# A change to a kernel

A Trainium2 kernel in raw Bass. Each change is traced through the code before it is run; then its result is given, and at the end why.

## The inputs

From the reference program:

~~~python
kernel_name = 'mk_dlrm_tower_d1_rec_r8_01dc1e'
~~~

The reference program's inputs, by name, type and shape:

~~~text
dense_ctx: float32 [1024, 16]
ids: int32 [1024, 32]
tbl_0: float32 [125000, 16]
tbl_1: float32 [1250, 16]
tbl_2: float32 [1000, 16]
tbl_3: float32 [125000, 16]
tbl_4: float32 [125000, 16]
tbl_5: float32 [1250, 16]
tbl_6: float32 [12500, 16]
tbl_7: float32 [1250, 16]
tbl_8: float32 [1000, 16]
tbl_9: float32 [1000, 16]
tbl_10: float32 [1250, 16]
tbl_11: float32 [125000, 16]
tbl_12: float32 [1250, 16]
tbl_13: float32 [12500, 16]
tbl_14: float32 [1250, 16]
tbl_15: float32 [1250, 16]
tbl_16: float32 [1000, 16]
tbl_17: float32 [1000, 16]
tbl_18: float32 [12500, 16]
tbl_19: float32 [125000, 16]
tbl_20: float32 [125000, 16]
tbl_21: float32 [1250, 16]
tbl_22: float32 [125000, 16]
tbl_23: float32 [125000, 16]
tbl_24: float32 [12500, 16]
tbl_25: float32 [125000, 16]
tbl_26: float32 [125000, 16]
tbl_27: float32 [125000, 16]
tbl_28: float32 [12500, 16]
tbl_29: float32 [125000, 16]
tbl_30: float32 [12500, 16]
tbl_31: float32 [1000, 16]
W_top1: float32 [272, 512]
b_top1: float32 [512]
W_top2: float32 [512, 256]
b_top2: float32 [256]
W_top3: float32 [256, 1]
L0_rec_W0: float32 [128, 1024]
L0_rec_b0: float32 [128]
L0_rec_W1: float32 [128, 2048]
L0_rec_b1: float32 [128]
L0_rec_W2: float32 [128, 2048]
L0_rec_b2: float32 [128]
~~~

## The kernel

This version passes the check below. Parts that the changes do not touch are left out, as marked.

~~~python
from contextlib import ExitStack
import concourse.bass as bass
from concourse import mybir
ALU = mybir.AluOpType
AXIS = mybir.AxisListType
ACT = mybir.ActivationFunctionType
F32 = mybir.dt.float32
F32R = mybir.dt.float32r
I32 = mybir.dt.int32
U32 = mybir.dt.uint32
P = 128
FIELDS = 32
EMBED = 16
HALF = 64
QUAD = 4
COLS = QUAD * P
TILES_PER_BLOCK = EMBED // QUAD
ITEM = 2
GROUP = 4
CHUNKS = FIELDS * HALF // P
GROUPS = CHUNKS // GROUP
ITEMS = CHUNKS // ITEM
XROWS = FIELDS + FIELDS // 2
# ... lines 24 to 29 left out
TOP1, TOP2 = 512, 256
def number(t):
    return TILES_PER_BLOCK * t[0] + t[1]
# ... lines 33 to 36 left out
TAIL = (0, -1)
SLOT = [(1, 0), (1, 1), (2, 0), (1, 2), (2, 1), (1, 3), (0, 0), (2, 2), TAIL, (1, 4), (0, 1),
        (2, 3), (1, 5), (2, 4), (1, 6), (2, 5), (1, 7), (2, 6), (2, 7)]
EARLY = {-1: [TAIL, (0, 0), (0, 1)],
         0: [(1, 0), (1, 1), (0, 0), (1, 2), TAIL, (1, 3), (0, 1), (1, 4), (1, 5), (1, 6), (1, 7)]}
TURN_AFTER = {-1: (0, 1), 0: (1, 4)}
START = 2
WHOLE, BY_POOL, BY_DVE = range(3)
SPLIT = (BY_POOL, BY_DVE)
# ... lines 46 to 54 left out
def kind_of(item, last):
    if item[0] < 2 or item == WHOLE2:
        return WHOLE
    return BY_DVE if last and item in LAST_BY_DVE else BY_POOL
# ... lines 59 to 66 left out
def of_kind(items, kind, last=False):
    return [x for x in items if x != TAIL and kind_of(x, last) == kind]
class Plan:
    def __init__(self, tiles):
        self.tiles = tiles
        self.steady = [len(of_kind(SLOT, kind)) for kind in (WHOLE, *SPLIT)]
        assert all(TILES_PER_BLOCK * n % ring == 0 for n, ring in zip(self.steady, RING))
    def items(self, s):
        return slot_items(number(s), self.tiles) if isinstance(s[0], int) else SLOT
    def is_last(self, s):
        return isinstance(s[0], int) and number(s) == self.tiles
    def kind(self, s, item):
        return kind_of(item, self.is_last(s))
    def before(self, kind, n):
        return sum(len(of_kind(slot_items(m, self.tiles), kind)) for m in range(-1, n))
    def rank(self, s, item):
        return of_kind(self.items(s), self.kind(s, item), self.is_last(s)).index(item)
    def entry(self, s, item):
        kind = self.kind(s, item)
        if isinstance(s[0], int):
            return self.before(kind, number(s)) + self.rank(s, item)
        return TILES_PER_BLOCK * self.steady[kind] * s[0] + self.before(kind, s[1]) + self.rank(s, item)
    def place(self, s, item, ring):
        kind = self.kind(s, item)
        if isinstance(s[0], int):
            return self.entry(s, item) % ring[kind]
        return (self.before(kind, s[1]) + self.rank(s, item)) % ring[kind]
def dlrm_tower(nc, dense_ctx, ids, tables, w_top1, b_top1, w_top2, b_top2, w_top3,
# ... lines 95 to 97 left out
    TILES = BLOCKS * TILES_PER_BLOCK
    assert len(tables) == FIELDS
    plan = Plan(TILES)
    LAST0, LAST1, LAST2 = (0, GROUP // ITEM - 1), (1, ITEMS - 1), (2, ITEMS - 1)
    with ExitStack() as ctx:
        def sb(name, shape, dt=F32):
            return ctx.enter_context(nc.sbuf_tensor(name, shape, dt))
        def sb_at(name, shape, dt=F32):
            size = BYTES
            for n in shape[1:]:
                size *= n
            tensor = sb(name, shape, dt)
            return tensor, nc.sbuf_base - size
        def over(name, shape, dt, address):
            return nc.alloc_sbuf_tensor_at(name, shape, dt, offset=address)
        def ps(name, shape):
            return ctx.enter_context(nc.psum_tensor(name, shape, F32))
        def sem(name):
            return ctx.enter_context(nc.semaphore(name))
# ... lines 117 to 124 left out
        wt_dense_parts = sb("wt_dense_parts", [P, TOP1], F32R)
        ident = sb("ident", [P, P])
        bias0 = sb("bias0", [P, 1])
        bias1 = sb("bias1", [P, 1])
        bias_kept = sb("bias_kept", [P, 1])
        bias_last = sb("bias_last", [P, 1])
        neg_last = sb("neg_last", [P, 1])
        last_tiles = sb("last_tiles", [P, 1])
        bt1 = sb("bt1", [P, TOP1 // P])
        bt2 = sb("bt2", [P, TOP2 // P])
        ids_sb = sb("ids_sb", [P, BLOCKS, FIELDS], I32)
        ids_now = sb("ids_now", [P, FIELDS], I32)
        emb, emb_at = sb_at("emb", [P, FIELDS, EMBED])
        looked_up = sb("looked_up", [P, FIELDS, EMBED])
# ... lines 139 to 145 stand in the diff
        tail_high, tail_high_at = sb_at("tail_high", [P, COLS], F32R)
        tail_parts, tail_parts_at = sb_at("tail_parts", [P, COLS], F32R)
        high = [None] + [[sb(f"high{kind}{r}", [P, ITEM, COLS], F32R) for r in range(RING[kind])]
                         for kind in SPLIT]
        unsplit, low = [None], [None]
        for kind in SPLIT:
            unsplit.append([])
            low.append([])
            for r in range(RING[kind]):
                raw, raw_at = sb_at(f"unsplit{kind}{r}", [P, ITEM, COLS])
                unsplit[kind].append(raw)
                low[kind].append(over(f"low{kind}{r}", [P, ITEM, COLS], F32R, raw_at))
        kept = [sb(f"kept{p}", [P, COLS]) for p in range(KEPT)]
        acc_kept = sb("acc_kept", [P, COLS])
        acc_last = sb("acc_last", [P, COLS])
        z_kept, z_kept_at = sb_at("z_kept", [P, batch])
# ... lines 162 to 168 stand in the diff
        wt1_high = over("wt1_high", WT, F32R, shifted_at + 2 * TOP1 * BYTES)
        wt2 = over("wt2", WT, F32, emb_at)
        wt2_low = over("wt2_low", WT, F32R, emb_at)
        wt2_high = over("wt2_high", WT, F32R, four_times_at)
        hidden1 = over("hidden1", [P, 2 * TOP1 // P, TOP1], F32, spread_at[0])
        hidden1_low = over("hidden1_low", [P, 2 * TOP1 // P, TOP1], F32R, spread_at[0])
        hidden1_high = over("hidden1_high", [P, 2 * TOP1 // P, TOP1], F32R, spread_at[0] + 2 * TOP1 // P * TOP1 * BYTES)
        y0 = ps("y0", [P, COLS])
        y1 = ps("y1", [P, COLS])
        y2 = [ps(f"y2_{p}", [P, COLS]) for p in range(2)]
        h0 = [ps(f"h0_{p}", [P, COLS]) for p in range(2)]
        h1 = ps("h1", [P, COLS])
        xT = ps("xT", [P, COLS])
        prep = [bank[:, :].rearrange("p (a b) -> p a b", b=P) for bank in y2]
        s_ids = sem("s_ids")
        s_w0 = sem("s_w0")
        s_w1 = sem("s_w1")
        s_w2 = sem("s_w2")
        s_ordered = sem("s_ordered")
        s_dense = sem("s_dense")
        s_biases = sem("s_biases")
        s_wt1 = sem("s_wt1")
        s_wt2 = sem("s_wt2")
        s_top_b = sem("s_top_b")
        s_ones = sem("s_ones")
        s_zero = sem("s_zero")
        s_ident = sem("s_ident")
        s_neg = sem("s_neg")
        s_sym = sem("s_sym")
        s_turned = sem("s_turned")
        s_stored = sem("s_stored")
        s_w_high = sem("s_w_high")
        s_tail_w = sem("s_tail_w")
        s_clear = sem("s_clear")
        s_denseT = sem("s_denseT")
        s_dense_high = sem("s_dense_high")
        s_dense_parts = sem("s_dense_parts")
        s_now = sem("s_now")
        s_block = sem("s_block")
        s_looked = sem("s_looked")
        s_emb = sem("s_emb")
        s_four = sem("s_four")
        s_xT = sem("s_xT")
        s_xrows = sem("s_xrows")
        s_xcols = sem("s_xcols")
        s_unwrapped = sem("s_unwrapped")
        s_rotated = sem("s_rotated")
# ... lines 216 to 228 stand in the diff
        s_h0 = sem("s_h0")
        s_h1 = sem("s_h1")
        s_kept0 = sem("s_kept0")
        s_kept1 = sem("s_kept1")
        s_sum_kept = sem("s_sum_kept")
        s_sum2 = sem("s_sum2")
        s_z = sem("s_z")
        s_top_high = sem("s_top_high")
        s_top_low = sem("s_top_low")
        s_hidden_low = sem("s_hidden_low")
        s_top = sem("s_top")
        s_relu = sem("s_relu")
        s_row = sem("s_row")
        s_out = sem("s_out")
        flat = lambda ap: ap.rearrange("p a b -> p (a b)")
        w1_raw = flat(spread[0][:, 0:6, :])
        w2_raw = flat(spread[0][:, 6:12, :])
        w0_raw = flat(spread[0][:, 12:14, :])
        w0_wide = flat(spread[1][:, 9:13, :])
        w0_dist = flat(spread[0][:, 14:16, :])
        w_turned = [flat(prod[r][:, :, :]) for r in range(4)]
        dense_wide = flat(spread[1][:, 0:2, :]).rearrange("p (n c) -> p n c", c=P)
# ... lines 251 to 259 stand in the diff
                     (2, 0, 0): xT, (2, 0, 1): y0, (2, 1, 0): xT, (2, 1, 1): y0,
                     (3, 0, 0): y2[0], (3, 1, 0): y2[1]}
        PREP_GROUPS = 2 + 2 * GROUPS
        block = ctx.enter_context(nc.Block())
        @block.sync
        def _(sp):
            sp.dma_start(ids_sb[:, :, :], ids.rearrange("(n p) f -> p n f", p=P)).then_inc(s_ids, 16)
            sp.dma_start(w0_raw, w0[:, :]).then_inc(s_w0, 16)
            ALL, MORE = FIELDS * HALF, (CHUNKS + WRAP - FIELDS) * HALF
            for to, of in ((slice(0, ALL), slice(0, ALL)), (slice(ALL, ALL + MORE), slice(0, MORE))):
                sp.dma_start(w1_raw[0:HALF, to], w1[HALF:P, of]).then_inc(s_w1, 16)
                sp.dma_start(w1_raw[HALF:P, to], w1[0:HALF, of]).then_inc(s_w1, 16)
            for to, of in ((slice(0, ALL), slice(0, ALL)), (slice(ALL, ALL + MORE), slice(0, MORE))):
                sp.dma_start(w2_raw[:, to], w2[:, of]).then_inc(s_w2, 16)
            for to, of in ((bias0[HALF:P, :], b0[HALF:P]), (bias1[0:HALF, :], b1[HALF:P]),
                           (bias_kept[0:HALF, :], b0[0:HALF]), (bias_kept[HALF:P, :], b1[0:HALF]),
                           (bias_last[:, :], b2)):
                sp.dma_start(to, of.rearrange("(p a) -> p a", a=1)).then_inc(s_biases, 16)
            def store_x(t):
                sp.wait_ge(s_xrows, number(t) + 1)
                sp.dma_start(xcols[number(t)], xrows[:, :]).then_inc(s_xcols, 16)
            def load_shifted(t):
                x = xcols[number(t)]
# ... lines 283 to 294 stand in the diff
                if not (isinstance(t[0], int) and number(t) < 2):
                    item = (2, GROUP // ITEM * (g + 1) - 1)
                    sp.wait_ge(s_made[plan.kind(after(t, -1), item)], plan.entry(after(t, -1), item) + 1)
                sp.dma_start(spread[k % 2][:, GROUP * g:GROUP * (g + 1), :],
                             bass.AP(x.tensor, x.offset + GROUP * g * COLS,
                                     [[2 * COLS, P // RUN], [0, RUN], [1, GROUP * COLS]])
                             ).then_inc(s_spread[k % 2][g], 16)
            def load_factors(t):
                store_x(t)
                load_shifted(t)
                load_spread(after(t, -1), GROUPS - 1)
                for g in range(GROUPS - 1):
                    load_spread(t, g)
            sp.wait_ge(s_clear, 2)
            for a in range(P // COPY):
                lanes = slice(COPY * a, COPY * a + DENSE)
                sp.dma_start(dense_wide[:, :, lanes], dense_ctx.rearrange("(n p) c -> p n c", p=P)).then_inc(s_dense, 16)
                sp.dma_start(wt_dense[lanes, :], w_top1[2 * P:2 * P + DENSE, :]).then_inc(s_dense, 16)
            sp.dma_start(wt3[:, :], w_top3.rearrange("(c p) n -> p (c n)", p=P), allow_slow_non_contiguous=True).then_inc(s_top_b, 16)
            sp.dma_start(bt1[:, :], b_top1.rearrange("(c p) -> p c", p=P), allow_slow_non_contiguous=True).then_inc(s_top_b, 16)
            sp.dma_start(bt2[:, :], b_top2.rearrange("(c p) -> p c", p=P), allow_slow_non_contiguous=True).then_inc(s_top_b, 16)
            sp.wait_ge(s_stored, PREP_GROUPS)
            store_x((0, 0))
            sp.wait_ge(s_xcols, 16)
# ... lines 319 to 322 left out
            sp.wait_ge(s_dense_parts, 1)
            sp.wait_ge(s_first, 2 * len(FIRST_ORDER))
            sp.wait_ge(s_xcols, 16 * 2)
# ... lines 326 to 333 left out
            with sp.Fori(0, BLOCKS - 1) as i:
# ... lines 335 to 338 left out
            sp.wait_ge(s_made[WHOLE], plan.entry((BLOCKS - 1, TILES_PER_BLOCK - 2), LAST0) + 1)
            sp.dma_start(wt1[:, :].rearrange("p (c n) -> p c n", n=TOP1),
                         w_top1[0:2 * P, :].rearrange("(c p) n -> p c n", p=P)).then_inc(s_wt1, 16)
            sp.wait_ge(s_four, TILES)
            sp.dma_start(wt2[:, :].rearrange("p (c n) -> p c n", n=TOP2),
                         w_top2.rearrange("(c p) n -> p c n", p=P)).then_inc(s_wt2, 16)
            for n in range(2):
                sp.wait_ge(s_row, n + 1)
                sp.dma_start(out.rearrange("b a -> a b")[:, TOP1 * n:TOP1 * (n + 1)],
                             y_rows[n][0:1, :]).then_inc(s_out, 16)
            sp.wait_ge(s_out, 32)
        @block.gpsimd
        def _(pool):
            pool.memset(ident[:, :], 0.0).then_inc(s_ones, 1)
            pool.wait_ge(s_ones, 1)
            pool.affine_select(out=ident[:, :], in_=ident[:, :], compare_op=ALU.not_equal, fill=1.0,
                               base=0, pattern=[[-1, P]], channel_multiplier=1).then_inc(s_ident, 1)
            pool.memset(tail_high[:, :].bitcast(F32), 0.0).then_inc(s_zero, 1)
            pool.wait_ge(s_ids, 16)
            def next_ids(b):
                pool.tensor_copy(ids_now[:, :], ids_sb[:, bass.ds(b, 1), :]).then_inc(s_now, 1)
                pool.wait_ge(s_now, b + 1)
                pool.sem_inc(s_block, 1)
            def begin(b):
                pool.wait_ge(s_looked, 16 * FIELDS * b)
                pool.wait_ge(s_emb, b)
                next_ids(b)
            def look_up(f):
                pool.indirect_dma_start(
                    out=looked_up[:, f, :], out_offset=None, in_=tables[f][:, :],
                    in_offset=bass.IndirectOffsetOnAxis(ap=ids_now[:, f:f + 1].bitcast(U32), axis=0),
                ).then_inc(s_looked, 16)
            def split_low(s, item):
                e, kind = plan.entry(s, item), BY_POOL
                pool.wait_ge(s_high[kind], e + 1)
                r = plan.place(s, item, RING)
                pool.tensor_tensor(low[kind][r][:, :, :], unsplit[kind][r][:, :, :],
                                   high[kind][r][:, :, :].bitcast(F32), ALU.subtract).then_inc(s_low[kind], 1)
            def split_tail(s):
                pool.wait_ge(s_tail_high, number(s) + 2)
                pool.wait_ge(s_tail_used, number(s) + 1)
                pool.tensor_tensor(tail_parts[:, :], tail[:, :], tail_high[:, :].bitcast(F32),
                                   ALU.subtract).then_inc(s_tail_low, 1)
            def slot(s):
                quarter = (s[1] + 2) % TILES_PER_BLOCK
                b = s[0] + (s[1] + 2) // TILES_PER_BLOCK + 1
                left = list(range(FIELDS // TILES_PER_BLOCK)) if not isinstance(b, int) or b < BLOCKS else []
                items = plan.items(s)
                mine = of_kind(items, BY_POOL, plan.is_last(s))
                def look_up_some(count):
                    for _ in range(count):
                        if left:
                            look_up(FIELDS // TILES_PER_BLOCK * quarter + left.pop(0))
                look_up_some(LOOKUPS_FIRST[quarter > 0])
                for n, item in enumerate(mine):
                    split_low(s, item)
                    if TAIL in items and item == (2, 2):
# ... lines 396 to 421 left out
        def _(pe):
# ... lines 423 to 428 left out
            def turn_dense():
                pe.wait_ge(s_dense, 16 * 2 * P // COPY)
                for b in range(BLOCKS):
                    last = pe.transpose((y0, y1)[b // GROUP][:, P * (b % GROUP):P * (b % GROUP + 1)], dense_wide[:, b, :],
# ... lines 433 to 435 left out
            pe.wait_ge(s_sym, 10)
            turn(0, GROUP, P, lambda c: w0_dist[:, P * c:P * (c + 1)])
            turn(1, 1, P, lambda c: w0_dist[:, P * GROUP:P * (GROUP + 1)])
            for g in range(2 * GROUPS):
                if g == GROUPS:
                    turn_dense()
                pe.wait_ge(s_ordered, g // 2 + 1)
                if g >= GROUPS:
                    for _ in range(IDLE_TURNS):
                        pe.transpose(xT[:, 0:P], ident[:, :], ident[:, :])
                turn(2 + g, GROUP, P, lambda c: w_turned[g // 2][:, P * (GROUP * (g % 2) + c):P * (GROUP * (g % 2) + c + 1)])
            pe.wait_ge(s_stored, PREP_GROUPS)
            with pe.Fori(0, IDLE_LOOPS):
                for _ in range(IDLE_TURNS):
                    pe.transpose(xT[:, 0:P], ident[:, :], ident[:, :])
            def turn_x(t):
                pe.wait_ge(s_four, number(t) + 1)
# ... lines 453 to 458 stand in the diff
                last.then_inc(s_xT, 1)
            def accumulator(s, layer):
                return y2[(s[1] - 1) % 2] if layer == 2 else (y0, y1)[layer]
            def begin_layer(s, layer):
                if layer == 0:
                    pe.wait_ge(s_kept0, number(s) + 1)
                elif layer == 1:
                    pe.wait_ge(s_kept1, number(s))
                elif not isinstance(s[0], int) or number(s) >= 2:
                    pe.wait_ge(s_sum2, number(s) - 2 + 1)
            def multiply(s, item):
# ... lines 470 to 473 left out
                e, kind = plan.entry(s, item), plan.kind(s, item)
                if kind == WHOLE:
                    z = prod[plan.place(s, item, RING)]
# ... lines 477 to 479 left out
                        last = pe.matmul(y[:, :], w, z[:, c, :], start=(n == 0 and c == 0),
                                         stop=(item in (LAST0, LAST1) and c == ITEM - 1))
                    last.then_inc(s_used[kind], 1)
                else:
                    z = high[kind][plan.place(s, item, RING)]
                    pe.wait_ge(s_high[kind], e + 1)
                    for c in range(ITEM):
                        for w in (w2T_high, w2T_low):
                            pe.matmul(y[:, :], w[:, ITEM * n + c, :], z[:, c, :],
                                      start=(n == 0 and c == 0 and w is w2T_high), stop=False)
            def multiply_low(s, item):
                layer, n = item
                if item == TAIL:
                    pe.wait_ge(s_tail_low, number(s) + 2)
                    pe.matmul(y0[:, :], w0T_tail[:, :], tail_parts[:, :], start=False, stop=False).then_inc(s_tail_used, 1)
                    return
                kind = plan.kind(s, item)
                z = low[kind][plan.place(s, item, RING)]
                pe.wait_ge(s_low[kind], plan.entry(s, item) + 1)
                for c in range(ITEM):
                    last = pe.matmul(accumulator(s, layer)[:, :], w2T_high[:, ITEM * n + c, :],
                                     z[:, c, :], start=False, stop=(item == LAST2 and c == ITEM - 1))
                last.then_inc(s_used[kind], 1)
            def slot(s, between={}):
                items = plan.items(s)
                nxt = after(s, 2)
                turn_after = (2, 4) if (2, 4) in items else TURN_AFTER.get(number(s))
                waiting = None
                for item in items:
                    if item != TAIL:
# ... lines 510 to 512 left out
                    waiting = item if item == TAIL or plan.kind(s, item) != WHOLE else None
                    if item in between:
                        first_unit(between[item])
                    if item == turn_after and (not isinstance(s[0], int) or number(nxt) < TILES):
# ... lines 517 to 519 left out
                        turn_x(nxt)
                if waiting:
                    multiply_low(s, waiting)
            turn_x((0, 0))
            pe.wait_ge(s_dense_parts, 1)
            def turn_rotated(t, n, c):
                pe.wait_ge(s_rotated, len(FIRST_ORDER) * t + n + 1)
                for e in range(QUAD):
                    last = pe.transpose(first_shifted[t][c][:, P * e:P * (e + 1)], rotated[t][c][:, P * e:P * (e + 1)],
                                        ident[:, :])
                last.then_inc(s_first, 1)
            for n, c in enumerate(FIRST_ORDER):
# ... lines 532 to 538 stand in the diff
            with pe.Fori(0, BLOCKS - 1) as i:
                for k in range(START, START + TILES_PER_BLOCK):
                    slot((i, k))
            def three_passes(y, w_high, w_low, z_high, z_low, start=False, stop=False):
                pe.matmul(y, w_high, z_high, start=start, stop=False)
                pe.matmul(y, w_low, z_high, start=False, stop=False)
                return pe.matmul(y, w_high, z_low, start=False, stop=stop)
            def top1(unit, col):
                _, n, m = unit
                rows = slice(TOP1 * n, TOP1 * (n + 1))
                cols = slice(TOP1 * col + P * m, TOP1 * col + P * (m + 1))
                return three_passes(unit_bank[unit][:, :], wt1_high[:, cols], wt1_low[:, cols],
                                    z_high[n][col][:, :], z_low[col][:, rows], stop=(col == 1))
            def top1_dense(unit):
                _, n, m = unit
                pe.matmul(unit_bank[unit][:, :], wt_dense_parts[:, P * m:P * (m + 1)],
                          dense_parts[:, TOP1 * n:TOP1 * (n + 1)], start=True, stop=False)
            def top2(unit):
                _, n, m = unit
                pe.wait_ge(s_hidden_low, TOP1 // P * (n + 1))
# ... lines 559 to 561 left out
                for c in range(TOP1 // P):
                    cols = slice(TOP2 * c + P * m, TOP2 * c + P * (m + 1))
                    of = TOP1 // P * n + c
                    last = three_passes(unit_bank[unit][:, :], wt2_high[:, cols], wt2_low[:, cols],
                                        hidden1_high[:, of, :], hidden1_low[:, of, :],
                                        start=(c == 0), stop=(c == TOP1 // P - 1))
                last.then_inc(s_top, 1)
            def top3(unit):
                _, n, _ = unit
# ... lines 571 to 588 left out
            pe.wait_ge(s_made[plan.kind((BLOCKS - 1, TILES_PER_BLOCK), LAST2)],
                       plan.entry((BLOCKS - 1, TILES_PER_BLOCK), LAST2) + 1)
# ... lines 591 to 607 left out
        @block.scalar
        def _(act):
            TOP_HIGH_AFTER = {(TILES - 1, (2, 2)): (0, 1), (TILES - 1, (2, 3)): (2,), (TILES - 1, (2, 4)): (3,),
                              (TILES, (2, 4)): (4,)}
            RELU_AFTER = {(TILES, (2, 3)): (1, 0, 0), (TILES, (2, 5)): (1, 0, 1), (TILES, (2, 7)): (1, 0, 2)}
            for r, (raw, s_w, landed) in enumerate(((w1_raw, s_w1, 64), (w1_raw, s_w1, 64), (w2_raw, s_w2, 32), (w2_raw, s_w2, 32))):
                act.wait_ge(s_w, landed)
                for half in range(2):
                    first = (2 * GROUP * (r % 2) + CHUNKS * half) * HALF
                    last = act.copy(w_turned[r].rearrange("p (c h i j) -> p h c i j", h=2, i=HALF // RUN, j=RUN)[:, half],
                                    bass.AP(raw.tensor, raw.offset + first,
                                            [list(raw.ap[0]), [HALF, 2 * GROUP], [2 * HALF + RUN, HALF // RUN], [1, RUN]]))
                last.then_inc(s_ordered, 1)
            act.wait_ge(s_biases, 5 * 16)
            act.wait_ge(s_zero, 1)
            act.wait_ge(s_denseT, 1)
            for n, bank in enumerate((y0, y1)):
                act.copy(dense_parts[:, TOP1 * n:TOP1 * (n + 1)], bank[:, :])
            act.wait_ge(s_dense, 16 * 2 * P // COPY)
            act.copy(wt_dense_parts[:, :], wt_dense).then_inc(s_dense_high, 1)
            def take_rows(t):
                b = t[0] + t[1] // TILES_PER_BLOCK
                act.wait_ge(s_looked, 16 * FIELDS * (b + 1))
                act.copy(emb[:, :, :], looked_up[:, :, :]).then_inc(s_emb, 1)
            def repeat_fields(t):
                q = t[1] % TILES_PER_BLOCK
                act.wait_ge(s_emb, t[0] + t[1] // TILES_PER_BLOCK + 1)
                act.wait_ge(s_xT, number(t))
                act.copy(four_times[:, :, :, :],
                         emb[:, :, QUAD * q:QUAD * (q + 1)].rearrange("p f e -> p e f").unsqueeze(2).to_broadcast(
                             [P, QUAD, GROUP, FIELDS])).then_inc(s_four, 1)
            def take_x(t):
# ... lines 640 to 645 stand in the diff
                    last = act.activation(h[to, :], y[lanes, :], ACT.Relu, bias=bias[lanes, :])
                last.then_inc(s_h, 1)
            def keep(t, y, half, s_kept):
                lanes = slice(half * HALF, half * HALF + HALF)
                act.activation(kept[t[1] % KEPT][lanes, :], y[lanes, :], ACT.Relu,
                               bias=bias_kept[lanes, :]).then_inc(s_kept, 1)
            def split_high(s, item):
                e, kind = plan.entry(s, item), plan.kind(s, item)
                act.wait_ge(s_made[kind], e + 1)
                r = plan.place(s, item, RING)
                act.copy(high[kind][r][:, :, :], unsplit[kind][r][:, :, :]).then_inc(s_high[kind], 1)
            def next_h0(s):
                act.wait_ge(s_used[WHOLE], plan.entry(s, LAST0) + 1)
                go_on(h0[(s[1] + 1) % 2], y0, 1, bias0, s_h0)
                if not isinstance(s[0], int) or number(s) >= 2:
                    act.wait_ge(s_sum_kept, number(s) - 1)
                keep(after(s, 1), y0, 0, s_kept0)
            def slot(s):
                items = plan.items(s)
                nxt = after(s, 2)
                more = not isinstance(s[0], int) or number(nxt) < TILES
                ready_after = (2, 2) if (2, 2) in items else (0, 0)
# ... lines 668 to 679 stand in the diff
                            top_high(part)
                    if isinstance(s[0], int) and (number(s), item) in RELU_AFTER:
                        if item == (2, 3):
                            act.wait_ge(s_top_b, 3 * 16)
                        relu(RELU_AFTER[number(s), item])
                    if more and item == x_after:
                        take_x(nxt)
                    if item == h0_after and LAST0 in items:
                        next_h0(s)
                    if more and item == ready_after:
                        if nxt[1] % TILES_PER_BLOCK == 0:
# ... lines 691 to 696 left out
                if LAST1 in items:
                    act.wait_ge(s_used[WHOLE], plan.entry(s, LAST1) + 1)
                    if LAST2 in items:
                        act.wait_ge(s_made[plan.kind(s, LAST2)], plan.entry(s, LAST2) + 1)
                    go_on(h1, y1, 0, bias1, s_h1)
                    keep(s, y1, 1, s_kept1)
            def top_high(part):
                n, col = part // 4, part % 4 % 2
                if part in (0, 1, 4):
                    act.wait_ge(s_tail_used, TILES)
                if part in (0, 1):
                    copy = act.copy(z_high[0][col][:, :], (z_kept, z_last)[col][:, 0:TOP1])
                elif part == 2:
                    act.wait_ge(s_wt1, 16)
                    copy = act.copy(wt1_high[:, :], wt1[:, :])
                elif part == 3:
                    act.wait_ge(s_wt2, 16)
                    act.wait_ge(s_xT, TILES)
                    act.wait_ge(s_xcols, 16 * TILES)
                    copy = act.copy(wt2_high[:, :], wt2[:, :])
                else:
                    act.wait_ge(s_z, 2 * BLOCKS + col)
                    copy = act.copy(z_high[1][col][:, :], (z_kept, z_last)[col][:, TOP1:2 * TOP1])
                copy.then_inc(s_top_high, 1)
            def relu(unit):
                layer, n, m = unit
                act.wait_ge(s_top, units_to(unit))
                bank = unit_bank[unit][:, :]
                if layer == 1:
                    of = TOP1 // P * n + m
                    act.activation(hidden1[:, of, :], bank, ACT.Relu, bias=bt1[:, m:m + 1])
                    act.activation(hidden1_high[:, of, :], bank, ACT.Relu, bias=bt1[:, m:m + 1]).then_inc(s_relu, 1)
                else:
                    act.activation(prod[2 * n + m][:, 0, :], bank, ACT.Relu, bias=bt2[:, m:m + 1]).then_inc(s_relu, 1)
            take_rows((0, 0))
            repeat_fields((0, 0))
            take_x((0, 0))
# ... lines 734 to 744 stand in the diff
                slot((0, k))
            with act.Fori(0, BLOCKS - 1) as i:
                for k in range(START, START + TILES_PER_BLOCK):
                    slot((i, k))
            for k in range(START, TILES_PER_BLOCK + 1):
                slot((BLOCKS - 1, k))
            relu((1, 0, 3))
            top_high(5)
            for unit in UNITS[UNITS.index((1, 0, 3)) + 1:]:
                if unit[0] < 3:
                    relu(unit)
        @block.vector
        def _(dve):
            dve.memset(dense_wide, 0.0).then_inc(s_clear, 1)
            dve.memset(wt_dense, 0.0).then_inc(s_clear, 1)
            wide = w0_wide.rearrange("p (f g) -> p f g", g=2 * FIELDS)
            raw = w0_raw.rearrange("p (f g) -> p f g", g=FIELDS)
            dve.wait_ge(s_w0, 16)
            for n in range(2):
                dve.tensor_tensor(wide[:, :, FIELDS * n:FIELDS * (n + 1)], raw, raw.rearrange("p f g -> p g f"),
                                  ALU.add).then_inc(s_sym, 1)
            dve.wait_ge(s_sym, 2)
# ... lines 767 to 781 stand in the diff
            dve.tensor_copy(w0_dist[:, FIELDS * (H + 1):FIELDS * (H + GROUP)].rearrange("p (a f) -> p a f", f=FIELDS),
                            once.unsqueeze(1).to_broadcast([P, GROUP - 1, FIELDS])).then_inc(s_sym, 1)
            homes = [w0T[:, :, :], w0T_tail[:, :]]
            homes += [w1T[:, GROUP * g:GROUP * (g + 1), :] for g in range(GROUPS)]
            homes += [w2T_high[:, GROUP * g:GROUP * (g + 1), :] for g in range(GROUPS)]
            lows = {2 + GROUPS + g: w2T_low[:, GROUP * g:GROUP * (g + 1), :] for g in range(GROUPS)}
            def dense_low():
                dve.wait_ge(s_dense_high, 1)
                for lanes in (slice(COPY, 2 * COPY), slice(3 * COPY, P)):
                    for n, bank in enumerate((y0, y1)):
                        rows = slice(TOP1 * n, TOP1 * (n + 1))
                        dve.tensor_tensor(dense_parts[lanes, rows], bank[lanes, :], dense_parts[lanes, rows].bitcast(F32),
                                          ALU.subtract)
                dve.tensor_tensor(wt_dense_parts[HALF:P, :], wt_dense[HALF:P, :], wt_dense_parts[HALF:P, :].bitcast(F32),
                                  ALU.subtract).then_inc(s_dense_parts, 1)
            for n, home in enumerate(homes):
# ... lines 798 to 809 left out
                elif n in lows:
# ... lines 811 to 819 left out
            dve.tensor_scalar(neg_last[:, :], bias_last[:, :], -1.0, None, ALU.mult).then_inc(s_neg, 1)
            dve.tensor_scalar(last_tiles[:, :], bias_last[:, :], float(TILES_PER_BLOCK), None, ALU.mult).then_inc(s_neg, 1)
            dve.wait_ge(s_neg, 2)
            dve.wait_ge(s_stored, PREP_GROUPS)
            dve.sem_inc(s_sum2, 1)
            dve.sem_inc(s_z, 1)
            def rotate(t):
                unwrapped_rows = unwrapped[t].rearrange("p (e w) -> p e w", w=XROWS)
                for to, fields in ((slice(0, FIELDS), FIELDS), (slice(FIELDS, XROWS), XROWS - FIELDS)):
                    dve.tensor_copy(unwrapped_rows[:, :, to], emb[:, 0:fields, QUAD * t:QUAD * (t + 1)].rearrange(
                        "p f e -> p e f")).then_inc(s_unwrapped, 1)
# ... lines 831 to 854 stand in the diff
                    if n == 0:
                        dve.wait_ge(s_h0, number(t) + 1)
                    if n % (GROUP // ITEM) == 0:
                        dve.wait_ge(s_spread[t[1] % 2][n // (GROUP // ITEM)], 16 * uses_of_parity(t))
                if item == (2, 0):
                    dve.wait_ge(s_h1, number(t) + 1)
                e, kind = plan.entry(s, item), plan.kind(s, item)
                if not isinstance(e, int) or e >= RING[kind]:
                    dve.wait_ge(s_used[kind], e - RING[kind] + 1)
                r = plan.place(s, item, RING)
                z = prod[r][:, :, :] if kind == WHOLE else unsplit[kind][r][:, :, :]
                dve.tensor_tensor(z, x[:, ITEM * n:ITEM * (n + 1), :],
                                  b[:, :].unsqueeze(1).to_broadcast([P, ITEM, COLS]), ALU.mult).then_inc(s_made[kind], 1)
            def split_low(s, item):
                e, kind = plan.entry(s, item), BY_DVE
                dve.wait_ge(s_high[kind], e + 1)
                r = plan.place(s, item, RING)
                dve.tensor_tensor(low[kind][r][:, :, :], unsplit[kind][r][:, :, :],
                                  high[kind][r][:, :, :].bitcast(F32), ALU.subtract).then_inc(s_low[kind], 1)
            def first_of_block(t, col):
# ... lines 875 to 877 left out
                if not isinstance(b, int) or b > 0:
# ... lines 879 to 889 left out
            def add_last(t):
                dve.wait_ge(s_used[plan.kind(after(t, 1), LAST2)], plan.entry(after(t, 1), LAST2) + 1)
                y = y2[t[1] % 2]
# ... lines 893 to 899 left out
            def fold(acc, z, t):
                b = t[0] + t[1] // TILES_PER_BLOCK
                dve.tensor_reduce(z[:, bass.ds(P * b, P)], acc[:, :].rearrange("p (e b) -> p b e", b=P),
# ... lines 903 to 914 left out
            def top_low(part):
# ... lines 916 to 920 left out
                else:
                    rows = slice(TOP1 * n, TOP1 * (n + 1))
                    dve.tensor_tensor(z_low[col][:, rows], (z_kept, z_last)[col][:, rows],
                                      z_high[n][col][:, :].bitcast(F32), ALU.subtract).then_inc(s_top_low, 1)
            def hidden_low(unit):
                _, n, m = unit
                dve.wait_ge(s_relu, units_to(unit, (1, 2)))
                of = TOP1 // P * n + m
                dve.tensor_tensor(hidden1_low[:, of, :], hidden1[:, of, :], hidden1_high[:, of, :].bitcast(F32),
                                  ALU.subtract).then_inc(s_hidden_low, 1)
            def slot(s):
# ... lines 932 to 938 stand in the diff
                    waiting = item if mine else None
                    if s[1] >= START and item == ADD_KEPT_AFTER:
                        add_kept(after(s, -2))
                    if s[1] >= START and item == FOLD_KEPT_AFTER:
                        fold_kept(after(s, -2))
                    if plan.is_last(s) and item == (2, 0):
                        add_kept(after(s, -2))
                    if plan.is_last(s) and item == (2, 3):
                        add_kept(after(s, -1))
                        fold_kept(after(s, -1))
                    if item == (2, 3) and s[1] >= START:
                        add_last(after(s, -2))
                    if isinstance(s[0], int) and (number(s), item) in TOP_LOW_AFTER:
                        for part in TOP_LOW_AFTER[number(s), item]:
                            top_low(part)
                    if isinstance(s[0], int) and (number(s), item) in HIDDEN_AFTER:
# ... lines 955 to 974 left out
            for m in range(TOP1 // P):
# ... lines 976 to 980 left out
def kernel(**inputs):
# ... lines 982 to 993 left out
    xcols = nc.dram_tensor("xcols", (tiles, XROWS, COLS), F32, kind="Internal").ap()
# ... lines 995 to 1000 left out
~~~

## The check

Each version is built for the chip and then run in the instruction-level simulator with its race detector on. The run must end, and the outputs must be finite and agree with the reference within bounds. A version can fail by a data race, a semaphore race, a deadlock, NaN or inf, wrong values, a read of memory that it has not written, or a refusal by the build. The simulator fills memory that was never written with NaN and refuses most reads of bytes that still belong to an earlier tile. The race detector takes semaphore waits and drains, with what follows from them, as order. Queue order serves between TensorE's matmuls and transposes, except in the row-tile case below; on another engine it does not order a compute instruction's write after an earlier compute instruction's read, whatever the distance. It also counts as data races, when nothing orders them, two engines on one PSUM bank and 32-partition quadrant, reads included; two matmuls from different row tiles of one tiling mode into one bank and quadrant; and two Pool instructions in which different Q7 cores both read or both write the same 16 partitions, the cores being counted from each operand's start partition. A wait on an engine's compute instruction covers its earlier compute instructions. Most reads of SBUF or PSUM bytes last written under another tensor's name are refused, padding included.

## Change 1, to the kernel above

~~~diff
--- before.py
+++ after.py
@@ -139,7 +139,7 @@
         four_times, four_times_at = sb_at("four_times", [P, QUAD, GROUP, FIELDS])
         xrows = sb("xrows", [XROWS, COLS])
         shifted, shifted_at = sb_at("shifted", [P, GROUP, COLS])
-        shifted_tail, shifted_tail_at = sb_at("shifted_tail", [P, COLS])
+        _, spare_at = sb_at("spare", [P, COLS])
         spread, spread_at = zip(*[sb_at(f"spread{p}", [P, CHUNKS, COLS]) for p in range(2)])
         prod = [sb(f"prod{r}", [P, ITEM, COLS]) for r in range(RING[WHOLE])]
         tail, tail_at = sb_at("tail", [P, COLS])
@@ -162,7 +162,7 @@
         z_last, z_last_at = sb_at("z_last", [P, batch])
         z_low = [over("z_kept_low", [P, batch], F32R, z_kept_at), over("z_last_low", [P, batch], F32R, z_last_at)]
         z_high = [[over("z_high00", [P, TOP1], F32R, tail_at), over("z_high01", [P, TOP1], F32R, tail_high_at)],
-                  [over("z_high10", [P, TOP1], F32R, tail_parts_at), over("z_high11", [P, TOP1], F32R, shifted_tail_at)]]
+                  [over("z_high10", [P, TOP1], F32R, tail_parts_at), over("z_high11", [P, TOP1], F32R, spare_at)]]
         WT = [P, 2 * TOP1]
         wt1 = over("wt1", WT, F32, shifted_at)
         wt1_low = over("wt1_low", WT, F32R, shifted_at)
@@ -216,13 +216,11 @@
         s_first = sem("s_first")
         s_first_rows = sem("s_first_rows")
         s_shifted = sem("s_shifted")
-        s_shifted_tail = sem("s_shifted_tail")
         s_spread = [[sem(f"s_spread{p}{g}") for g in range(GROUPS)] for p in range(2)]
         s_made = [sem(f"s_made{kind}") for kind in (WHOLE, *SPLIT)]
         s_high = [None] + [sem(f"s_high{kind}") for kind in SPLIT]
         s_low = [None] + [sem(f"s_low{kind}") for kind in SPLIT]
         s_used = [sem(f"s_used{kind}") for kind in (WHOLE, *SPLIT)]
-        s_tail = sem("s_tail")
         s_tail_high = sem("s_tail_high")
         s_tail_low = sem("s_tail_low")
         s_tail_used = sem("s_tail_used")
@@ -251,9 +249,9 @@
         wt_dense = spread[1][:, 2, :]
         FIRST_AT = (3, 9)
         unwrapped = [flat(spread[1][:, n:n + 1, :])[:, 0:QUAD * XROWS] for n in FIRST_AT]
-        rotated = [[spread[1][:, n + 1 + c, :] for c in range(GROUP + 1)] for n in FIRST_AT]
-        first_shifted = [[y1, y2[0], y2[1], h1, h0[1]], [y2[1], h1, h0[1], y2[0], y2[0]]]
-        FIRST_ORDER = [GROUP, 0, 1, 2, 3]
+        rotated = [[spread[1][:, n + 1 + c, :] for c in range(GROUP)] for n in FIRST_AT]
+        first_shifted = [[y1, y2[0], y2[1], h1], [y2[1], h1, h0[1], y2[0]]]
+        FIRST_ORDER = [0, 1, 2, 3]
         y_rows = [acc_kept, acc_last]
         unit_bank = {(1, 0, 0): y0, (1, 0, 1): y1, (1, 0, 2): h0[0], (1, 0, 3): h0[1],
                      (1, 1, 0): y1, (1, 1, 1): h0[0], (1, 1, 2): h0[1], (1, 1, 3): h1,
@@ -283,12 +281,9 @@
                 sp.wait_ge(s_xcols, 16 * (number(t) + 1))
                 for j in range(GROUP):
                     sp.dma_start(shifted[FIELDS * j:FIELDS * (j + 1), :, :],
-                                 bass.AP(x.tensor, x.offset + GROUP * j * COLS,
+                                 bass.AP(x.tensor, x.offset + (GROUP * j + 1) * COLS,
                                          [[COLS, FIELDS], [1, GROUP * COLS]])
                                  ).then_inc(s_shifted, 16)
-                for j in range(GROUP):
-                    sp.dma_start(shifted_tail[FIELDS * j:FIELDS * (j + 1), :],
-                                 x[FIELDS // 2:XROWS, :]).then_inc(s_shifted_tail, 16)
             def load_spread(t, g):
                 x = xcols[number(t)]
                 k = t[1]
@@ -453,6 +448,7 @@
                 if not (isinstance(t[0], int) and number(t) == 0):
                     pe.wait_ge(s_xrows, number(t))
                     pe.wait_ge(s_made[WHOLE], plan.entry(after(t, -2), LAST0) + 1)
+                    pe.wait_ge(s_tail_high, number(t))
                 for e in range(QUAD):
                     last = pe.transpose(xT[:, P * e:P * (e + 1)],
                                         four_times[:, e, :, :].rearrange("p a f -> p (a f)"), ident[:, :])
@@ -532,7 +528,7 @@
                 turn_rotated(0, n, c)
             slot((0, -1))
             for n, c in enumerate(FIRST_ORDER):
-                pe.wait_ge(s_first_rows, len(FIRST_ORDER) + (1 if c == 3 else 0))
+                pe.wait_ge(s_first_rows, len(FIRST_ORDER))
                 turn_rotated(1, n, c)
             for k in range(START):
                 slot((0, k))
@@ -640,6 +636,10 @@
                 act.wait_ge(s_xT, number(t) + 1)
                 act.wait_ge(s_xcols, 16 * number(t))
                 act.copy(xrows[:, :], xT[0:XROWS, :]).then_inc(s_xrows, 1)
+                act.wait_ge(s_tail_low, number(t))
+                act.activation(tail_high[HALF:P, :], xT[HALF:P, :], ACT.Square)
+                act.activation(tail[HALF:P, :], xT[HALF:P, :], ACT.Square)
+                act.activation(tail[0:HALF, :].bitcast(F32R), xT[0:HALF, :], ACT.Square).then_inc(s_tail_high, 1)
             def go_on(h, y, half, bias, s_h):
                 lanes = slice(half * HALF, half * HALF + HALF)
                 for to in (slice(0, HALF), slice(HALF, P)):
@@ -668,12 +668,7 @@
                 h0_after = (2, 4) if (2, 4) in items else None
                 x_after = (2, 5) if (2, 5) in items else None
                 for item in items:
-                    if item == TAIL:
-                        act.wait_ge(s_tail, number(s) + 2)
-                        act.wait_ge(s_tail_low, number(s) + 1)
-                        act.copy(tail[0:HALF, :].bitcast(F32R), tail[0:HALF, :])
-                        act.copy(tail_high[HALF:P, :], tail[HALF:P, :]).then_inc(s_tail_high, 1)
-                    elif plan.kind(s, item) != WHOLE:
+                    if item != TAIL and plan.kind(s, item) != WHOLE:
                         split_high(s, item)
                     if isinstance(s[0], int) and (number(s), item) in TOP_HIGH_AFTER:
                         for part in TOP_HIGH_AFTER[number(s), item]:
@@ -734,11 +729,10 @@
             def take_first(t):
                 for n, c in enumerate(FIRST_ORDER):
                     act.wait_ge(s_first, len(FIRST_ORDER) * t + n + 1)
-                    act.copy(shifted_tail[:, :] if c == GROUP else shifted[:, c, :], first_shifted[t][c][:, :]).then_inc(
+                    act.copy(shifted[:, c, :], first_shifted[t][c][:, :]).then_inc(
                         s_first_rows, 1)
             take_first(0)
             slot((0, -1))
-            act.wait_ge(s_tail, 1)
             act.wait_ge(s_made[WHOLE], GROUP // ITEM)
             take_first(1)
             for k in range(START):
@@ -767,15 +761,16 @@
             def diagonal(ap, width, start, count):
                 return bass.AP(ap.tensor, ap.offset + start, [list(ap.ap[0]), [width + 1, count]])
             H = FIELDS // 2
-            for a in range(GROUP):
+            for a in reversed(range(GROUP)):
                 dve.tensor_copy(w0_dist[:, P * a:P * (a + 1)].rearrange("p (j f) -> p j f", f=FIELDS),
-                                bass.AP(w0_wide.tensor, w0_wide.offset + a,
+                                bass.AP(w0_wide.tensor, w0_wide.offset + a + 1,
                                         [list(w0_wide.ap[0]), [GROUP, GROUP], [2 * FIELDS + 1, FIELDS]])).then_inc(s_sym, 1)
             dve.wait_ge(s_sym, 3)
-            dve.tensor_copy(w0_dist[:, 0:FIELDS], diagonal(w0_raw, FIELDS, 0, FIELDS)).then_inc(s_sym, 1)
-            dve.tensor_copy(w0_dist[:, FIELDS * H:FIELDS * H + H],
+            dve.tensor_copy(w0_dist[:, FIELDS * H:FIELDS * (H + 1)],
+                            diagonal(w0_raw, FIELDS, 0, FIELDS)).then_inc(s_sym, 1)
+            dve.tensor_copy(w0_dist[:, FIELDS * (H - 1):FIELDS * (H - 1) + H],
                             diagonal(w0_raw, FIELDS, H, H)).then_inc(s_sym, 1)
-            dve.tensor_copy(w0_dist[:, FIELDS * H + H:FIELDS * (H + 1)],
+            dve.tensor_copy(w0_dist[:, FIELDS * (H - 1) + H:FIELDS * H],
                             diagonal(w0_raw, FIELDS, H * FIELDS, H)).then_inc(s_sym, 1)
             dve.wait_ge(s_sym, 9)
             once = w0_dist[:, FIELDS * H:FIELDS * (H + 1)]
@@ -831,24 +826,18 @@
                 dve.wait_ge(s_unwrapped, 2 * (t + 1))
                 for c in FIRST_ORDER:
                     dve.tensor_copy(rotated[t][c].rearrange("p (e a f) -> p e a f", a=GROUP, f=FIELDS),
-                                    bass.AP(unwrapped[t].tensor, unwrapped[t].offset + (c if c < GROUP else FIELDS // 2),
-                                            [list(unwrapped[t].ap[0]), [XROWS, QUAD],
-                                             [GROUP if c < GROUP else 0, GROUP], [1, FIELDS]])).then_inc(s_rotated, 1)
+                                    bass.AP(unwrapped[t].tensor, unwrapped[t].offset + c + 1,
+                                            [list(unwrapped[t].ap[0]), [XROWS, QUAD], [GROUP, GROUP], [1, FIELDS]])).then_inc(s_rotated, 1)
             def multiply(s, item):
                 layer, n = item
                 t = after(s, {0: 1, 1: 0, 2: -1}[layer])
                 if isinstance(s[0], int) and number(s) < 1 and layer == 0:
-                    dve.wait_ge(s_first_rows, len(FIRST_ORDER) * number(t) + {TAIL: 1, (0, 0): 3, (0, 1): 5}[item])
+                    dve.wait_ge(s_first_rows, len(FIRST_ORDER) * number(t) + {(0, 0): 2, (0, 1): 4}[item])
                 elif item == (0, 0):
                     dve.wait_ge(s_shifted, 16 * GROUP * (number(t) - 1))
                 if item == (0, 0):
                     dve.wait_ge(s_xT, number(t) + 1)
-                if item == TAIL:
-                    if not isinstance(t[0], int) or number(t) > 1:
-                        dve.wait_ge(s_shifted_tail, 16 * GROUP * (number(t) - 1))
-                    dve.wait_ge(s_tail_low, number(t))
-                    dve.tensor_tensor(tail[:, :], shifted_tail[:, :], xT[:, :], ALU.mult).then_inc(s_tail, 1)
-                    return
+                    dve.wait_ge(s_tail_high, number(t) + 1)
                 x = shifted if layer == 0 else spread[t[1] % 2]
                 b = (xT, h0[t[1] % 2], h1)[layer]
                 if layer == 1:
@@ -932,7 +921,9 @@
                 waiting = None
                 items = plan.items(s)
                 for item in items:
-                    mine = item != TAIL and plan.kind(s, item) == BY_DVE
+                    if item == TAIL:
+                        continue
+                    mine = plan.kind(s, item) == BY_DVE
                     multiply(s, item)
                     if waiting:
                         split_low(s, waiting)
~~~

### Trace

**1. The hunks in order.**
- a. SBUF `shifted_tail` becomes the unused `spare`, same size.
- b. `z_high11` lies over `spare_at`.
- c. `s_shifted_tail` and `s_tail` are removed.
- d. `rotated` has 4 entries. `first_shifted` becomes `[y1, y2[0], y2[1], h1]` and `[y2[1], h1, h0[1], y2[0]]`. `FIRST_ORDER` has length 4.
- e. `load_shifted` reads from row `4j + 1`. The `shifted_tail` DMAs go.
- f. PE `turn_x` waits `s_tail_high >= number(t)`.
- g. The PE wait before `turn_rotated(1, ...)` is always `s_first_rows >= 4`.
- h. ACT `take_x` waits `s_tail_low >= number(t)`, then runs three `Square` activations out of PSUM `xT` into `tail_high` and `tail`. The last increments `s_tail_high`.
- i. The ACT TAIL block goes.
- j. `take_first` writes only `shifted`. `act.wait_ge(s_tail, 1)` goes.
- k. `w0_dist`: reversed order, offset `+1`, diagonals swapped between blocks 15 and 16.
- l. `rotate` offset `c + 1`, new `s_first_rows` counts, DVE TAIL product removed, DVE `(0, 0)` waits `s_tail_high`.
- m. The DVE `slot` skips TAIL.

**2. Weights (k).** Block d = 4j + a of chunk a formerly held distance d. It now reads offset `a + 1 + 4j + 65f`, distance 1 to 16. The largest offset is 3 + 1 + 12 + 65·31 = 2031, below 32·64 = 2048. Distance 16 is a = 3, j = 3, columns 480 to 511, which equals `FIELDS * (H - 1)` = 480. With the reversed loop a = 3 is the first copy, after two `s_sym` increments, so `wait_ge(s_sym, 3)` orders the overwrite after it. The pure diagonal goes to columns 512 to 543, which `once` reads after `s_sym >= 9` (2 + 4 + 3). The total stays 10, as PE expects.

**3. Data shifts (e, l).** The DMA's first row is `4j + 1 + f` and it spans 4 rows: at most 13 + 31 + 3 = 47, inside XROWS = 48. In `rotate` the largest inner index is 3 + 1 + 12 + 31 = 47 < 48. Both give distance 4j + c + 1, matching step 2. The tail term is now x·x, matching the diagonal weights.

**4. Bank `xT`, ACT against DVE and PE (f, h, l).** Can DVE's layer-0 product read `xT` while ACT squares it? At `(0, 0)` DVE waits `s_tail_high >= number(t) + 1`, which the last Square of `take_x(t)` gives and which covers the copy and both earlier Squares. `(0, 1)` comes later on DVE in both `SLOT` and `EARLY`. PE overwrites `xT` for tile t only after `s_tail_high >= number(t)` (Squares of t − 1) and `s_made[WHOLE]` for `LAST0`. The next `take_x` follows `s_xT`. No two engines meet on this bank.

**5. `tail` and `tail_high` against Pool (h, i).** `take_x` runs once per tile, so `s_tail_high` reaches t + 1 after tile t. `split_tail(s)` handles t = s + 1 and waits `number(s) + 2` = t + 1, which agrees. ACT's rewrite for tile t waits `s_tail_low >= t`, Pool's read of tile t − 1. For tile 0, `act.wait_ge(s_zero, 1)` precedes `take_x((0, 0))`, ordering the write after the memset of `tail_high`. All 128 partitions of `tail` are written under the name `tail`. Rows 0 to 63 of `tail_high` keep the memset zeros. The three Squares write disjoint bytes and only read `xT`.

**6. Progress.** `take_x(1)` needs `split_tail(-1)`, which needs `s_tail_high >= 1` (`take_x(0)`, at the start) and `s_tail_used >= 0`. `take_x(2)` needs `split_tail(0)`, which needs `take_x(1)` and PE's tail matmul of slot −1. That matmul is the first item of `EARLY[-1]` and needs only `split_tail(-1)`. In steady state `take_x(s + 2)` sits after `(2, 5)` and Pool's `split_tail(s)` near `(2, 2)` of the same slot. Its inputs come from slot s − 1. The placement of `take_x` and `split_tail` in the early slots is in omitted lines. The printed waits form no cycle.

**7. The first rows on DVE (d, j, l).** Counts for t = 0: `(0, 0)` waits 2 (chunks 0, 1), `(0, 1)` waits 4. For t = 1: 6 and 8. These match four copies per tile. `take_first(1)` overwrites `shifted` after `s_made[WHOLE] >= 2`, DVE's two products of slot −1. The dropped `s_tail` wait guarded only `shifted_tail`.

**8. Banks of the first tiles (d, g).** `turn_rotated(1)` writes `y2[1]`, `h1`, `h0[1]`, `y2[0]` after `s_first_rows >= 4`, so all ACT reads of `take_first(0)` are done. The old extra wait covered reuse of `y2[0]` within tile 1, which no longer occurs.

Who touches these banks after `take_first(1)`?
- `h0[1]` is written by `go_on(h0[(s[1] + 1) % 2], ...)` for s = 0, on ACT, the engine that read it at n = 2. It first waits `s_used[WHOLE]` for `LAST0` of slot 0. That PE matmul consumes DVE's `(0, 1)`, which waited `s_first_rows >= 8`, so the read is covered.
- `h1` is written by `go_on(h1, ...)` in slot 0 after `s_used[WHOLE]` for `LAST1` = `(1, 7)`. PE ran `(0, 1)` earlier in `EARLY[0]`, so the same chain covers it.
- `y2[0]` is first accumulated in slot 1 ((1 − 1) % 2 = 0), and `y2[1]` in slot 2. Both come after PE's `(0, 1)` of slot 0.
- `y1` is written at `(1, 0)` of slot 0, after PE's wait for `s_first_rows >= 4`.

**9. Waits lost with the removed blocks.** DVE's TAIL step waited `s_first_rows`, `s_shifted_tail` and `s_tail_low`. In slot −1 `(0, 0)` now carries the stronger wait of 2.

The first DMA into `shifted` (tile 2) must follow `take_first(1)` and DVE's slot-0 reads. The SP lines that order it are omitted. The later loads follow `store_x(t)` ← `s_xrows` ← `s_xT` ← `turn_x(t)`, which waits `s_made[WHOLE]` for `LAST0` of slot t − 2, the last read of `shifted` for tile t − 1. For t = 2 that is slot 0's `(0, 1)`, which follows `s_first_rows >= 8`.

SP's `s_first >= 2 * len(FIRST_ORDER)` becomes 8, the number of PE increments.

**10. Reuse at the end (a, b).** `z_high00` over `tail` and `z_high01` over `tail_high` wait `s_tail_used >= TILES`. That follows `s_tail_low` = TILES, hence Pool's last read and the last Squares. `z_high11` over `spare` is written by `top_high(5)` before `top1` reads it, and nothing but `z_high11` touches `spare`. SBUF use is unchanged.

**11. Operands and values.** ScalarE may read PSUM. Input and output lanes start on the same partition (0 or 64). The Trainium skill, "ScalarE: Activation LUTs", lists square in the 1-ULP budget class. Rows 0 to 63 yield the rounded square minus zero, and rows 64 to 127 yield the full square minus the rounded one. This is the same high/low split as before. The two Squares on rows 64 to 127 read the same input, so their difference is the rounding residue.

**12. Weighing.** Indices, counts and bank reuse all close on printed lines. The riskiest new access is ACT's Square reading `xT` beside DVE's product and PE's next transpose. It is closed by `dve.wait_ge(s_tail_high, number(t) + 1)` and `pe.wait_ge(s_tail_high, number(t))`. The remaining doubt is the early-slot order in omitted lines, which could hide a cycle through `s_tail_low`. The forecast is a pass.

Verdict before the run: it passes the check (chance of passing: 77 in 100).

### Result

The version passed the check. It also gave the right result on a Trainium2 chip.

## Why change 1 passed

A near version failed with a data race:

~~~text
PsumBankConflict: PSUM bank conflict (core 0): Activation READ(xT) and the earlier DVE READ(xT) both use PSUM bank 7, partitions 64-95, and nothing orders them: the earlier instruction is DVE instruction #43 and engine Activation is only synchronized with DVE instructions through #42.
Prior Instruction I-2844 : DVE TensorTensor wait:S[s_xT]>=1 out=[dt.float32@prod0_set:[[1024, 128], [1, 1024]]] in=[dt.float32@shifted_set:[[2048, 128], [1, 1024]], dt.float32@xT_set:[[512, 128], [0, 2], [1, 512]]] op=AluOpType.mult  update:S[s_made0]++1
[cut]
~~~

From that version to this one (the hunks that bear on the fault; 7 others are left out):

~~~diff
--- before.py
+++ after.py
@@ -636,4 +637,8 @@
                 act.wait_ge(s_xcols, 16 * number(t))
                 act.copy(xrows[:, :], xT[0:XROWS, :]).then_inc(s_xrows, 1)
+                act.wait_ge(s_tail_low, number(t))
+                act.activation(tail_high[HALF:P, :], xT[HALF:P, :], ACT.Square)
+                act.activation(tail[HALF:P, :], xT[HALF:P, :], ACT.Square)
+                act.activation(tail[0:HALF, :].bitcast(F32R), xT[0:HALF, :], ACT.Square).then_inc(s_tail_high, 1)
             def go_on(h, y, half, bias, s_h):
                 lanes = slice(half * HALF, half * HALF + HALF)
@@ -664,12 +669,5 @@
                 x_after = (2, 5) if (2, 5) in items else None
                 for item in items:
-                    if item == TAIL:
-                        act.wait_ge(s_xT, number(s) + 2)
-                        act.wait_ge(s_tail_low, number(s) + 1)
-                        act.activation(tail_high[HALF:P, :], xT[HALF:P, :], ACT.Square)
-                        act.activation(tail[HALF:P, :], xT[HALF:P, :], ACT.Square).then_inc(s_tail_high, 1)
-                        act.wait_ge(s_tail_used, number(s) + 1)
-                        act.activation(tail_parts[0:HALF, :], xT[0:HALF, :], ACT.Square).then_inc(s_tail_square, 1)
-                    elif plan.kind(s, item) != WHOLE:
+                    if item != TAIL and plan.kind(s, item) != WHOLE:
                         split_high(s, item)
                     if isinstance(s[0], int) and (number(s), item) in TOP_HIGH_AFTER:
@@ -840,4 +838,5 @@
                 if item == (0, 0):
                     dve.wait_ge(s_xT, number(t) + 1)
+                    dve.wait_ge(s_tail_high, number(t) + 1)
                 x = shifted if layer == 0 else spread[t[1] % 2]
                 b = (xT, h0[t[1] % 2], h1)[layer]
~~~

The riskiest place is PSUM bank `xT`, read by both ScalarE and VectorE. The deciding rule is in the Trainium skill, "PSUM — Partial Sum Buffer": two engines on one bank and quadrant collide, reads included, with status 1004 and wrong data. The message agrees.

The near version squared `xT` at ACT's `TAIL` item behind `act.wait_ge(s_xT, number(s) + 2)`. DVE's `(0, 0)` product was released by the same increment: I-2844 shows `s_xT>=1`. The message names partitions 64-95, so the ACT read is likely the first Square on `xT[HALF:P, :]`.

This version moves the Squares into `take_x` and adds `dve.wait_ge(s_tail_high, number(t) + 1)`, which the last Square satisfies. For tile 0 the move alone orders the pair: `take_x((0, 0))` precedes `take_first(0)`, and DVE waits `s_first_rows >= 2`. From tile 2 on, the `s_shifted` chain starts at `s_xrows`, incremented by the copy before the Squares, so that chain misses them. The new wait covers them. In steady slots so does DVE's `s_h1` wait at `(2, 0)`, which precedes `(0, 0)` in `SLOT`: the `go_on(h1, ...)` that satisfies it follows `take_x` in ACT's preceding slot (removing only the new wait: not run). In the passing kernel ACT's `take_x` read `xT` only through that copy, which those two chains ordered.

`pe.wait_ge(s_tail_high, number(t))` holds the next transpose back until the Squares finish.

The trace in hindsight. The forecast was right. Step 4 decided it.

False: step 1k, "swapped between blocks 15 and 16". The diagonal moved from block 0 to block 16, and distance 16 from block 16 to block 15; step 2 has the new places right. Step 6, "needs only `split_tail(-1)`": `waiting = item if item == TAIL` defers that `start=False` matmul, likely behind `(0, 0)`, so it also depends on DVE's first product.

Steps 6, 8 (early `next_h0`), 9 (first `shifted` load) and 10 (`top1` after `top_high(5)`) rested on left-out lines. The completed run settles the feared cycle through `s_tail_low`; the chip run also gave right values.

To carry over. When a read of a PSUM bank moves from one engine to another, list every engine that reads that bank and find a wait between each pair; a shared wait on the producer orders neither reader against the other. Check that the guarding increment sits on the last of the new reads, on a later compute instruction or explicit drain of that engine, or behind a wait or an explicit drain that covers those reads, since an existing chain may start at an earlier instruction.
